# Five-step gated graph network on one core in hand-synchronised Bass: a count matrix built from sorted edges, a GRU update over column ranges, then residual and layernorm

A Trainium2 kernel in raw Bass, reviewed for correctness before it was run.

## The reference

~~~python
import numpy as np
import jax
import jax.numpy as jnp
def _softmax(x, axis=-1):
    return jax.nn.softmax(x, axis=axis)
def _gelu(x):
    return jax.nn.gelu(x, approximate=True)
def _silu(x):
    return jax.nn.silu(x)
def _sigmoid(x):
    return jax.nn.sigmoid(x)
def _layernorm(x, axis=-1, eps=1e-05):
    m = jnp.mean(x, axis=axis, keepdims=True)
    v = jnp.var(x, axis=axis, keepdims=True)
    return (x - m) / jnp.sqrt(v + eps)
def _scatter_add(tgt, idx, src, axis=0):
    return tgt.at[idx].add(src)
def _segment_sum(src, seg, n):
    return jax.ops.segment_sum(src, seg, n)
kernel_name = 'mk_gnn_resnorm_d1_gnn_r32_179265'
def setup_inputs(seed: int=0):
    np.random.seed(seed)
    _w = jnp.asarray
    def _rec_inputs():
        import jax
        import jax.numpy as jnp
        _gk = jax.random.key(seed)
        x = -0.0003713 + 1 * jax.random.normal(jax.random.fold_in(_gk, 1), (3125, 128), jnp.float32)
        src = jax.random.randint(jax.random.fold_in(_gk, 2), (50000,), 0, 3125, jnp.int32)
        dst = jax.random.randint(jax.random.fold_in(_gk, 3), (50000,), 0, 3125, jnp.int32)
        _o = jnp.argsort(dst, stable=True)
        src = src[_o]
        dst = dst[_o]
        return (x, src, dst)
    x, src, dst = _rec_inputs()
    def _L0_gnn_setup():
        import jax, jax.numpy as jnp
        import numpy as np
        N_NODES = 3125
        N_EDGES = 18750
        H = 128
        NUM_STEPS = 5
        key = jax.random.key(seed)
        ks = jax.random.split(key, 8)
        s = 0.05
        return {'x': jax.random.normal(ks[0], (N_NODES, H), dtype=jnp.float32), 'edge_index': jax.random.randint(ks[1], (2, N_EDGES), 0, N_NODES, dtype=jnp.int64), 'W_msg': jax.random.normal(ks[2], (H, H), dtype=jnp.float32) * s, 'b_msg': jax.random.normal(ks[3], (H,), dtype=jnp.float32) * s, 'W_ih': jax.random.normal(ks[4], (3 * H, H), dtype=jnp.float32) * s, 'W_hh': jax.random.normal(ks[5], (3 * H, H), dtype=jnp.float32) * s, 'b_ih': jax.random.normal(ks[6], (3 * H,), dtype=jnp.float32) * s, 'b_hh': jax.random.normal(ks[7], (3 * H,), dtype=jnp.float32) * s}
    _L0_gnn_all = _L0_gnn_setup()
    _L0_gnn_in = {k: v for k, v in _L0_gnn_all.items() if k in ('W_msg', 'b_msg', 'W_ih', 'W_hh', 'b_ih', 'b_hh')}
    del _L0_gnn_all
    return {'x': x, 'src': src, 'dst': dst, 'L0_gnn_W_msg': _L0_gnn_in['W_msg'], 'L0_gnn_b_msg': _L0_gnn_in['b_msg'], 'L0_gnn_W_ih': _L0_gnn_in['W_ih'], 'L0_gnn_W_hh': _L0_gnn_in['W_hh'], 'L0_gnn_b_ih': _L0_gnn_in['b_ih'], 'L0_gnn_b_hh': _L0_gnn_in['b_hh']}
def reference(x, src, dst, L0_gnn_W_msg, L0_gnn_b_msg, L0_gnn_W_ih, L0_gnn_W_hh, L0_gnn_b_ih, L0_gnn_b_hh):
    import jax
    import jax.numpy as jnp
    def _L0_gnn_ref(x, edge_index, W_msg, b_msg, W_ih, W_hh, b_ih, b_hh):
        import jax, jax.numpy as jnp
        import numpy as np
        N_NODES = 3125
        N_EDGES = 18750
        H = 128
        NUM_STEPS = 5
        num_nodes = x.shape[0]
        row, col = (edge_index[0], edge_index[1])
        def step(h, _):
            messages = h[col] @ W_msg.T + b_msg
            agg = jax.ops.segment_sum(messages, row, num_segments=num_nodes)
            gi = agg @ W_ih.T + b_ih
            gh = h @ W_hh.T + b_hh
            i_r, i_z, i_n = jnp.split(gi, 3, axis=-1)
            h_r, h_z, h_n = jnp.split(gh, 3, axis=-1)
            r = jax.nn.sigmoid(i_r + h_r)
            z = jax.nn.sigmoid(i_z + h_z)
            n = jnp.tanh(i_n + r * h_n)
            h_new = (1.0 - z) * n + z * h
            return (h_new, None)
        h, _ = jax.lax.scan(step, x, None, length=NUM_STEPS)
        return h
    edge_index = jnp.stack([src, dst])
    x = _layernorm(x + _L0_gnn_ref(x, edge_index, L0_gnn_W_msg, L0_gnn_b_msg, L0_gnn_W_ih, L0_gnn_W_hh, L0_gnn_b_ih, L0_gnn_b_hh), axis=-1)
    return x
_drawn_inputs = setup_inputs
def setup_inputs(seed=0):
    import zlib
    import numpy as np
    out = dict(_drawn_inputs(seed))
    spreads = {}
    factors = {}
    for name, (base, spread) in spreads.items():
        noise = np.random.default_rng([zlib.crc32(name.encode()), seed]).standard_normal(out[name].shape)
        drawn = base * np.exp(spread * noise) if base else spread * noise
        out[name] = jnp.asarray(drawn.astype(out[name].dtype))
    for name, factor in factors.items():
        out[name] = (out[name] * factor).astype(out[name].dtype)
    return out
~~~

## The kernel

A first version; none has passed the check yet.

The kernel turns the edge list into a dense on-chip matrix of edge counts, so that each step's gather and segment sum become matmuls. Edges sorted by `dst` are cut into 200 windows of 16 nodes. One-hot products form the counts, and DMAs spread them into `A`. Messages are split into three bf16 parts so that the aggregation keeps fp32 accuracy, and the GRU runs on the transposed state in eight ranges of 400 columns. The five engines overlap through counted semaphores primed with initial credits, and the last phase adds `x` and normalises.

~~~python
from contextlib import ExitStack
import numpy as np
import concourse.bass as bass
from concourse import mybir
ALU = mybir.AluOpType
ACT = mybir.ActivationFunctionType
F32 = mybir.dt.float32
F16 = mybir.dt.float16
BF16 = mybir.dt.bfloat16
I32 = mybir.dt.int32
P = 128
H = 128
STEPS = 5
EPS = 1e-5
GROUP = 16
RANGES = P // GROUP
WIN = 384
CHUNKS = WIN // P
BANKS = 8
BANK = 512
RING = 4
def gnn_kernel(nc, x, src, dst, w_msg, b_msg, w_ih, w_hh, b_ih, b_hh, out):
    N = x.shape[0]
    E = src.shape[0]
    KT = -(-N // P)
    GT = P // GROUP
    TAIL = N - (KT - 1) * P
    NG = KT * GT
    SETS = 2
    GS = NG // SETS
    RB = NG * GROUP // RANGES
    NP = RANGES * RB
    DR = 125
    DW = E // DR
    UNITS = -(-KT // 2)
    assert GS * SETS == NG and NP == NG * GROUP and NP >= N and DR * DW == E and (KT - 1) % 2 == 0
    with ExitStack() as ctx:
        def sb(name, shape, dt):
            return ctx.enter_context(nc.sbuf_tensor(name, shape, dt))
        def sem(name):
            return ctx.enter_context(nc.semaphore(name))
        A = sb("A", [P, KT, NP], F16)
        parts = sb("parts", [P, KT, 3, H], BF16)
        hT = sb("hT", [P, NP], F32)
        scratch = sb("scratch", [P, 3840], F32)
        ident = sb("ident", [P, P], F32)
        wT = sb("wT", [P, 7, P], F32)
        bmsg = sb("bmsg", [P, H], F32)
        bih = sb("bih", [P, 3], F32)
        bhh = sb("bhh", [P, 3], F32)
        brz = sb("brz", [P, 2], F32)
        ones = sb("ones", [P, 1], F32)
        small = sb("small", [P, 16], F32)
        smalli = sb("smalli", [P, 8], I32)
        flag = sb("flag", [1, 1], I32)
        PS = ctx.enter_context(nc.psum_tensor("PS", [P, BANKS, BANK], F32))
        def view(t, lo, n, dt=F32):
            size = 2 if dt in (F16, BF16) else 4
            own = 2 if t.dtype in (F16, BF16) else 4
            flat = t[:, lo // own:(lo + n * size) // own]
            return flat if dt == t.dtype else flat.bitcast(dt)
        class Flat:
            def __init__(self, ap, dt):
                self.ap, self.dtype = ap, dt
            def __getitem__(self, k):
                return self.ap[k]
        A_flat = Flat(A[:, :, :].rearrange("p k n -> p (k n)"), F16)
        parts_flat = Flat(parts[:, :, :, :].rearrange("p k t h -> p (k t h)"), BF16)
        s_flat = Flat(scratch[:, :], F32)
        at = [(KT - 5) * NP * 2]
        def prep(n, dt):
            v = view(A_flat, at[0], n, dt)
            at[0] += n * 4
            return v
        dst_rows = prep(DW, I32)
        below = prep(NG, F32)
        thr_row = prep(NG, F32)
        row_of = prep(SETS * DW, I32).rearrange("p (s w) -> p s w", s=SETS)
        win_dst = prep(SETS * WIN, I32).rearrange("p (s w) -> p s w", s=SETS)
        win_src = prep(SETS * WIN, I32).rearrange("p (s w) -> p s w", s=SETS)
        key = prep(SETS * WIN, F32).rearrange("p (s w) -> p s w", s=SETS)
        valid = prep(SETS * WIN, F32).rearrange("p (s w) -> p s w", s=SETS)
        rng = prep(SETS * WIN, F32).rearrange("p (s w) -> p s w", s=SETS)
        rowin = prep(SETS * WIN, F32).rearrange("p (s w) -> p s w", s=SETS)
        place_c, place_q = prep(WIN, I32), prep(WIN, I32)
        assert at[0] <= KT * NP * 2
        x_nodes = view(parts_flat, 0, KT * H, F32).rearrange("p (k h) -> p k h", k=KT)
        w_raw = view(s_flat, 0, 7 * P, F32).rearrange("p (g h) -> p g h", g=7)
        hot = view(parts_flat, 0, RING * CHUNKS * (P + RB), F16).rearrange(
            "p (r c w) -> p r c w", r=RING, c=CHUNKS)
        keyT = view(parts_flat, KT * H * 4, NG * CHUNKS, F32)
        rowT = view(parts_flat, KT * H * 4 + NG * CHUNKS * 4, NG * CHUNKS, F32)
        stage = view(s_flat, 0, 2 * GT * RB, F16).rearrange("p (s q r) -> p s q r", s=2, q=GT)
        iota_row = view(s_flat, 2 * GT * RB * 2, RB, F16)
        iota_key = view(s_flat, 2 * GT * RB * 2 + RB * 2, P, F16)
        at2 = [0]
        def work(n):
            v = view(s_flat, at2[0], n, F32)
            at2[0] += 4 * n
            return v
        agg = [work(RB) for _ in range(2)]
        gate_r, gate_z, pre_n, cand, diff = (work(RB) for _ in range(5))
        msg32 = [work(2 * H).rearrange("p (k h) -> p k h", k=2) for _ in range(2)]
        rest = [work(2 * H).rearrange("p (k h) -> p k h", k=2) for _ in range(2)]
        assert at2[0] <= 3840 * 4
        y = view(A_flat, 0, KT * H, F32).rearrange("p (k h) -> p k h", k=KT)
        stats = view(A_flat, KT * H * 4, KT * 6, F32).rearrange("p (k s) -> p k s", k=KT)
        mv = view(A_flat, KT * H * 4 + 1024, KT * 2, F32).rearrange("p (k s) -> p k s", k=KT)
        std = view(A_flat, KT * H * 4 + 2048, KT, F32)
        rstd = view(A_flat, KT * H * 4 + 3072, KT, F32)
        res = view(A_flat, KT * H * 4 + 4096, KT * H, F32).rearrange("p (k h) -> p k h", k=KT)
        thr_part = small[0:GS, 0:2]
        row_f = small[0:GS, 2:4]
        before = small[0:GS, 4:6]
        matched = small[0:GS, 6:8]
        start_f = small[0:GS, 8:10]
        first_dst = small[0:DR, 10:11]
        eps = small[:, 11:12]
        row_i = smalli[0:GS, 0:2]
        start_i = smalli[0:GS, 2:4]
        dst_in, x_in, w_in, b_in = (sem(n) for n in ("dst_in", "x_in", "w_in", "b_in"))
        tail_zeroed, zeroed, consts_made = sem("tail_zeroed"), sem("zeroed"), sem("consts_made")
        prep_chain = sem("prep_chain")
        below_made, rows_counted, rows_set, rows_in = (sem(n) for n in ("below_made", "rows_counted", "rows_set", "rows_in"))
        starts_set, windows_in = sem("starts_set"), [sem("windows_in0"), sem("windows_in1")]
        keys_made, keys_turned, matched_made, matched_summed, flag_set = (
            sem(n) for n in ("keys_made", "keys_turned", "matched_made", "matched_summed", "flag_set"))
        w_turned, w_kept, x_turned, x_kept = (sem(n) for n in ("w_turned", "w_kept", "x_turned", "x_kept"))
        hots_ready, counted, count_kept = sem("hots_ready"), sem("counted"), sem("count_kept")
        stored = [sem("stored0"), sem("stored1")]
        h_ready, msg_made, msg32_ready, part1_done, rest_done, part2_done, parts_ready = (
            sem(n) for n in ("h_ready", "msg_made", "msg32_ready", "part1_done", "rest_done", "part2_done", "parts_ready"))
        agg_made, agg_kept, rz_made, n_made, rz_ready, n_half, pre_ready, cand_ready, d_made, zd_made = (
            sem(n) for n in ("agg_made", "agg_kept", "rz_made", "n_made", "rz_ready", "n_half", "pre_ready",
                             "cand_ready", "d_made", "zd_made"))
        mains_over, y_zeroed, x2_in, out_turned, y_made, stats_made, mv_made, std_made, rstd_made, res_made, out_stored = (
            sem(n) for n in ("mains_over", "y_zeroed", "x2_in", "out_turned", "y_made", "stats_made", "mv_made", "std_made",
                             "rstd_made", "res_made", "out_stored"))
        def by_place(nodes, tiles):
            whole = nodes[0:(KT - 1) * P, :].rearrange("(k q c) h -> q c k h", q=GT, c=GROUP)
            pairs = [(whole[q], tiles[q:P:GT, 0:KT - 1, :]) for q in range(GT)]
            for q in range(-(-TAIL // GROUP)):
                n = min(GROUP, TAIL - q * GROUP)
                first = (KT - 1) * P + q * GROUP
                pairs.append((nodes[first:first + n, :], tiles[q:q + GT * (n - 1) + 1:GT, KT - 1, :]))
            return pairs
        dst_2d = dst.rearrange("(a b) -> a b", b=DW)
        src_2d = src.rearrange("(a b) -> a b", b=DW)
        MOVES = GT + -(-TAIL // GROUP)
        block = ctx.enter_context(nc.Block())
        @block.sync
        def _(sp):
            sp.dma_start(dst_rows[0:DR, :], dst_2d).then_inc(dst_in, 16)
            sp.wait_ge(tail_zeroed, 1)
            for nodes, places in by_place(x, x_nodes):
                sp.dma_start(places, nodes).then_inc(x_in, 16)
            sp.wait_ge(flag_set, 1)
            fast = sp.value_load(flag[0:1, 0:1], min_val=0, max_val=1)
            with sp.If(fast == 1):
                with sp.Fori(0, (KT - 1) // 2) as i:
                    for s in range(2):
                        sp.wait_ge(count_kept, i * (2 * GT) + (GT * (s + 1) + RING))
                        for r in range(RANGES):
                            sp.dma_start(
                                A[:, bass.ds(i * 2 + s, 1), r * RB:(r + 1) * RB].rearrange("p k n -> p (k n)"),
                                stage[r * GROUP:(r + 1) * GROUP, s, :, :]).then_inc(stored[s], 16)
                sp.wait_ge(count_kept, NG + RING)
                for r in range(RANGES):
                    sp.dma_start(A[:, KT - 1, r * RB:(r + 1) * RB],
                                 stage[r * GROUP:(r + 1) * GROUP, 0, :, :]).then_inc(stored[0], 16)
            with sp.Else():
                sp.wait_ge(flag_set, 1)
            sp.wait_ge(mains_over, 1)
            sp.wait_ge(y_zeroed, 1)
            for nodes, places in by_place(x, y):
                sp.dma_start(places, nodes).then_inc(x2_in, 16)
            sp.wait_ge(res_made, KT)
            for nodes, places in by_place(out, res):
                sp.dma_start(nodes, places).then_inc(out_stored, 16)
            sp.wait_ge(out_stored, 16 * MOVES)
        @block.gpsimd
        def _(pool):
            nc.gpsimd.memset(x_nodes[:, KT - 1, :], 0.0).then_inc(tail_zeroed, 1)
            nc.gpsimd.iota(thr_row[0:DR, :], pattern=[[GROUP, NG]], base=0, channel_multiplier=0,
                           allow_small_or_imprecise_dtypes=True)
            nc.gpsimd.iota(thr_part, pattern=[[GROUP * GS, SETS]], base=0, channel_multiplier=GROUP,
                           allow_small_or_imprecise_dtypes=True)
            nc.gpsimd.memset(ones[:, :], 1.0).then_inc(consts_made, 1)
            nc.gpsimd.memset(ident[:, :], 0.0).then_inc(zeroed, 1)
            pool.wait_ge(zeroed, 1)
            nc.gpsimd.affine_select(out=ident[:, :], in_=ident[:, :], compare_op=ALU.not_equal, fill=1.0,
                                    base=0, pattern=[[-1, P]], channel_multiplier=1).then_inc(consts_made, 1)
            nc.gpsimd.iota(iota_row, pattern=[[1, RB]], base=0, channel_multiplier=0,
                           allow_small_or_imprecise_dtypes=True)
            nc.gpsimd.iota(iota_key, pattern=[[1, P]], base=1, channel_multiplier=0,
                           allow_small_or_imprecise_dtypes=True)
            nc.gpsimd.memset(eps, EPS).then_inc(consts_made, 1)
            pool.wait_ge(rows_set, 1)
            for s in range(SETS):
                nc.gpsimd.indirect_dma_start(
                    out=row_of[0:GS, s, :], out_offset=None, in_=dst_2d,
                    in_offset=bass.IndirectOffsetOnAxis(ap=row_i[:, s:s + 1], axis=0)).then_inc(rows_in, 16)
            pool.wait_ge(starts_set, 1)
            for s in range(SETS):
                for data, to in ((dst_2d, win_dst), (src_2d, win_src)):
                    nc.gpsimd.indirect_dma_start(
                        out=to[0:GS, s, :], out_offset=None, in_=data,
                        in_offset=bass.IndirectOffsetOnAxis(ap=start_i[:, s:s + 1], axis=1)).then_inc(windows_in[s], 16)
            pool.wait_ge(flag_set, 1)
            fast = pool.value_load(flag[0:1, 0:1], min_val=0, max_val=1)
            with pool.If(fast == 1):
                with pool.Fori(0, STEPS) as t:
                    for u in range(UNITS):
                        k = 2 * u
                        n, w = P, min(2, KT - k)
                        pool.wait_ge(part2_done, t * UNITS + (u + 1))
                        nc.gpsimd.tensor_tensor(parts[0:n, k:k + w, 2, :], rest[u % 2][0:n, 0:w, :],
                                                parts[0:n, k:k + w, 1, :], ALU.subtract).then_inc(parts_ready, 1)
            with pool.Else():
                pool.wait_ge(flag_set, 1)
            pool.wait_ge(mains_over, 1)
            nc.gpsimd.memset(y[:, KT - 1, :], 0.0).then_inc(y_zeroed, 1)
        @block.tensor
        def _(pe):
            pe.wait_ge(consts_made, 3)
            pe.wait_ge(w_in, 48)
            for g in range(7):
                mm = pe.transpose(PS[:, 6 + g // 4, (g % 4) * P:(g % 4 + 1) * P], w_raw[:, g, :], ident[:, :])
            mm.then_inc(w_turned, 1)
            pe.wait_ge(below_made, 1)
            for s in range(SETS):
                mm = pe.matmul(PS[0:GS, 0, s:s + 1], below[0:DR, s * GS:(s + 1) * GS], ones[0:DR, :],
                               start=True, stop=True)
            mm.then_inc(rows_counted, 1)
            pe.wait_ge(x_in, 16 * MOVES)
            for k in range(KT):
                b = k // 4
                if k % 4 == 0:
                    if b >= 2:
                        pe.wait_ge(x_kept, b - 1)
                mm = pe.transpose(PS[:, 5 if b % 2 else 1, (k % 4) * P:(k % 4 + 1) * P], x_nodes[:, k, :], ident[:, :])
                if k % 4 == 3 or k == KT - 1:
                    mm.then_inc(x_turned, 1)
            pe.wait_ge(x_kept, -(-KT // 4))
            for s in range(SETS):
                pe.wait_ge(keys_made, s + 1)
                for a, t in enumerate((key, rowin)):
                    for c in range(CHUNKS):
                        mm = pe.transpose(PS[:, 1 + 2 * s + a, c * GS:(c + 1) * GS],
                                          t[0:GS, s, c * P:(c + 1) * P], ident[0:GS, 0:GS])
                mm.then_inc(keys_turned, 1)
            pe.wait_ge(matched_made, 1)
            for s in range(SETS):
                mm = pe.matmul(PS[0:1, 0, 8:9], matched[:, s:s + 1], ones[0:GS, :], start=(s == 0), stop=(s == 1))
            mm.then_inc(matched_summed, 1)
            pe.wait_ge(w_kept, 1)
            pe.wait_ge(flag_set, 1)
            fast = pe.value_load(flag[0:1, 0:1], min_val=0, max_val=1)
            with pe.If(fast == 1):
                def count(g, q):
                    pe.wait_ge(hots_ready, g + (q + 1))
                    pe.wait_ge(count_kept, g + (q + 1))
                    for c in range(CHUNKS):
                        mm = pe.matmul(PS[:, q % RING, 0:RB], hot[:, q % RING, c, 0:P], hot[:, q % RING, c, P:P + RB],
                                       start=(c == 0), stop=(c == CHUNKS - 1))
                    mm.then_inc(counted, 1)
                pe.sem_inc(counted, RING)
                with pe.Fori(0, (KT - 1) // 2) as i:
                    for q in range(2 * GT):
                        count(i * (2 * GT), q)
                for q in range(GT):
                    count((KT - 1) * GT, q)
                def gates(t, b):
                    hb = hT[:, b * RB:(b + 1) * RB]
                    gb = agg[b % 2]
                    pe.wait_ge(agg_kept, t * RANGES + (b + 1 + 2))
                    pe.wait_ge(rz_ready, t * RANGES + (b + 1))
                    for g in range(2):
                        pe.matmul(PS[:, 2 + g, 0:RB], wT[:, 3 + g, :], hb, start=True, stop=False)
                        mm = pe.matmul(PS[:, 2 + g, 0:RB], wT[:, g, :], gb, start=False, stop=True)
                    mm.then_inc(rz_made, 1)
                    pe.wait_ge(pre_ready, t * RANGES + (b + 1))
                    pe.matmul(PS[:, 4, 0:RB], wT[:, 5, :], hb, start=True, stop=True)
                    pe.matmul(PS[:, 5, 0:RB], wT[:, 2, :], gb, start=True, stop=True).then_inc(n_made, 1)
                pe.wait_ge(stored[0], 16 * RANGES * ((KT - 1) // 2 + 2))
                pe.wait_ge(stored[1], 16 * RANGES * ((KT - 1) // 2 + 1))
                with pe.Fori(0, STEPS) as t:
                    pe.wait_ge(h_ready, t * RANGES + RANGES)
                    for u in range(UNITS):
                        pe.wait_ge(msg32_ready, t * UNITS + (u + 1))
                        for k in range(2 * u, min(2 * u + 2, KT)):
                            mm = pe.matmul(PS[:, 6 + u % 2, (k % 2) * H:(k % 2 + 1) * H], hT[:, k * P:(k + 1) * P], wT[:, 6, :],
                                           start=True, stop=True)
                        mm.then_inc(msg_made, 1)
                    for b in range(RANGES):
                        pe.wait_ge(agg_kept, t * RANGES + (b + 1))
                        for k in range(KT):
                            if b == 0 and k % 2 == 0:
                                pe.wait_ge(parts_ready, t * UNITS + (k // 2 + 1 + 2))
                            if b > 0 and k == KT // 2:
                                gates(t, b - 1)
                            for j in range(3):
                                mm = pe.matmul(PS[:, b % 2, 0:RB], parts[:, k, j, :],
                                               A[:, k, b * RB:(b + 1) * RB],
                                               start=(k == 0 and j == 0), stop=(k == KT - 1 and j == 2))
                        mm.then_inc(agg_made, 1)
                    gates(t, RANGES - 1)
                pe.sem_inc(mains_over, 1)
            with pe.Else():
                pe.wait_ge(flag_set, 1)
            pe.wait_ge(h_ready, RANGES * (STEPS + 1))
            for k in range(KT):
                if k % 4 == 0 and k >= 16:
                    pe.wait_ge(y_made, k // 4 - 3)
                mm = pe.transpose(PS[:, 4 + (k // 4) % 4, (k % 4) * P:(k % 4 + 1) * P], hT[:, k * P:(k + 1) * P],
                                  ident[:, :])
                if k % 4 == 3 or k == KT - 1:
                    mm.then_inc(out_turned, 1)
        @block.scalar
        def _(act):
            act.dma_start(w_raw[:, 0:3, :], w_ih.rearrange("(g p) h -> p g h", p=P)).then_inc(w_in, 16)
            act.dma_start(w_raw[:, 3:6, :], w_hh.rearrange("(g p) h -> p g h", p=P)).then_inc(w_in, 16)
            act.dma_start(w_raw[:, 6, :], w_msg).then_inc(w_in, 16)
            act.dma_start(bmsg[:, :], b_msg.rearrange("(a h) -> a h", a=1).partition_broadcast(P)
                          if False else bass.AP(tensor=b_msg.tensor, offset=b_msg.offset, ap=[[0, P], [1, H]])
                          ).then_inc(b_in, 16)
            with nc.allow_non_contiguous_dma(reason="biases to partitions, 384 numbers each"):
                act.dma_start(bih[:, :], b_ih.rearrange("(g p) -> p g", p=P)).then_inc(b_in, 16)
                act.dma_start(bhh[:, :], b_hh.rearrange("(g p) -> p g", p=P)).then_inc(b_in, 16)
            act.wait_ge(w_turned, 1)
            nc.scalar.activation(wT[:, 0:4, :], PS[:, 6, :].rearrange("p (g h) -> p g h", g=4), ACT.Copy)
            nc.scalar.activation(wT[:, 4:7, :], PS[:, 7, 0:3 * P].rearrange("p (g h) -> p g h", g=3),
                                 ACT.Copy).then_inc(w_kept, 1)
            for b in range(-(-KT // 4)):
                n = min(4 * P, NP - 4 * b * P)
                act.wait_ge(x_turned, b + 1)
                nc.scalar.activation(hT[:, 4 * b * P:4 * b * P + n], PS[:, 5 if b % 2 else 1, 0:n],
                                     ACT.Copy).then_inc(x_kept, 1)
            act.wait_ge(consts_made, 3)
            act.wait_ge(flag_set, 1)
            fast = act.value_load(flag[0:1, 0:1], min_val=0, max_val=1)
            with act.If(fast == 1):
                def keep_count(g, s, q):
                    act.wait_ge(counted, g + (q + 1 + RING))
                    nc.scalar.activation(stage[:, s, q % GT, :], PS[:, q % RING, 0:RB], ACT.Copy).then_inc(count_kept, 1)
                act.sem_inc(count_kept, RING)
                act.sem_inc(stored[0], 16 * RANGES)
                act.sem_inc(stored[1], 16 * RANGES)
                with act.Fori(0, (KT - 1) // 2) as i:
                    for s in range(2):
                        act.wait_ge(stored[s], i * (16 * RANGES) + 16 * RANGES)
                        for q in range(s * GT, (s + 1) * GT):
                            keep_count(i * (2 * GT), s, q)
                act.wait_ge(stored[0], 16 * RANGES * ((KT - 1) // 2 + 1))
                for q in range(GT):
                    keep_count((KT - 1) * GT, 0, q)
                act.wait_ge(stored[0], 16 * RANGES * ((KT - 1) // 2 + 2))
                act.wait_ge(stored[1], 16 * RANGES * ((KT - 1) // 2 + 1))
                act.sem_inc(agg_kept, 2)
                act.sem_inc(rz_ready, 1)
                act.sem_inc(h_ready, RANGES)
                def part(t, u, j):
                    k = 2 * u
                    n, w = P, min(2, KT - k)
                    if j == 0:
                        act.wait_ge(msg32_ready, t * UNITS + (u + 1 + 2))
                        nc.scalar.activation(parts[0:n, k:k + w, 0, :], msg32[u % 2][0:n, 0:w, :],
                                             ACT.Copy).then_inc(part1_done, 1)
                    else:
                        act.wait_ge(rest_done, t * UNITS + (u + 1 + 2))
                        nc.scalar.activation(parts[0:n, k:k + w, 1, :], rest[u % 2][0:n, 0:w, :],
                                             ACT.Copy).then_inc(part2_done, 1)
                with act.Fori(0, STEPS) as t:
                    part(t, 0, 0)
                    for u in range(UNITS):
                        if u + 1 < UNITS:
                            part(t, u + 1, 0)
                        part(t, u, 1)
                    for b in range(RANGES):
                        c = t * RANGES
                        act.wait_ge(agg_made, c + (b + 1))
                        act.wait_ge(n_made, c + (b + 1))
                        nc.scalar.activation(agg[b % 2], PS[:, b % 2, 0:RB], ACT.Copy).then_inc(agg_kept, 1)
                        act.wait_ge(rz_made, c + (b + 1))
                        act.wait_ge(h_ready, c + (RANGES + b))
                        nc.scalar.activation(gate_r, PS[:, 2, 0:RB], ACT.Sigmoid, bias=brz[:, 0:1])
                        nc.scalar.activation(gate_z, PS[:, 3, 0:RB], ACT.Sigmoid, bias=brz[:, 1:2]).then_inc(rz_ready, 1)
                        act.wait_ge(pre_ready, c + (b + 2))
                        nc.scalar.activation(cand, pre_n, ACT.Tanh, bias=bih[:, 2:3]).then_inc(cand_ready, 1)
            with act.Else():
                act.wait_ge(flag_set, 1)
            act.wait_ge(mv_made, KT)
            nc.scalar.activation(std[:, :], mv[:, :, 1], ACT.Sqrt, bias=eps).then_inc(std_made, 1)
        @block.vector
        def _(dve):
            order = [0]
            def link(ins):
                order[0] += 1
                ins.then_inc(prep_chain, 1)
                dve.wait_ge(prep_chain, order[0])
            dve.wait_ge(dst_in, 16)
            link(nc.vector.tensor_copy(first_dst, dst_rows[0:DR, 0:1]))
            dve.wait_ge(consts_made, 1)
            nc.vector.tensor_scalar(below[0:DR, :], thr_row[0:DR, :], first_dst, None, ALU.is_gt).then_inc(below_made, 1)
            dve.wait_ge(rows_counted, 1)
            link(nc.vector.tensor_scalar(row_f, PS[0:GS, 0, 0:SETS], -1.0, 0.0, ALU.add, ALU.max))
            nc.vector.tensor_copy(row_i, row_f).then_inc(rows_set, 1)
            dve.wait_ge(b_in, 48)
            nc.vector.tensor_tensor(brz[:, :], bih[:, 0:2], bhh[:, 0:2], ALU.add)
            dve.wait_ge(rows_in, 32)
            for s in range(SETS):
                last = nc.vector.tensor_scalar(key[0:GS, :, :].rearrange("p s w -> p (s w)")[:, 0:DW], row_of[0:GS, s, :],
                                               thr_part[:, s:s + 1], 0.0, ALU.is_lt, ALU.add,
                                               accum_out=before[:, s:s + 1])
                link(last)
            link(nc.vector.scalar_tensor_tensor(out=start_f, in0=row_f, scalar=float(DW), in1=before,
                                                op0=ALU.mult, op1=ALU.add))
            nc.vector.tensor_scalar(start_i, start_f, float(E - WIN), None, ALU.min).then_inc(starts_set, 1)
            for s in range(SETS):
                d, r, k, v, a, w = (t[0:GS, s, :] for t in (win_dst, win_src, key, valid, rng, rowin))
                r2, r3 = place_c[0:GS, :], place_q[0:GS, :]
                dve.wait_ge(windows_in[s], 32)
                link(nc.vector.tensor_scalar(k, d, thr_part[:, s:s + 1], None, ALU.subtract))
                link(nc.vector.tensor_scalar(v, k, 0.0, None, ALU.is_ge))
                link(nc.vector.scalar_tensor_tensor(out=v, in0=k, scalar=float(GROUP), in1=v, op0=ALU.is_lt,
                                                    op1=ALU.mult, accum_out=matched[:, s:s + 1]))
                link(nc.vector.tensor_scalar(r2, r, GROUP - 1, None, ALU.bitwise_and))
                link(nc.vector.tensor_scalar(r3, r, 4, GT - 1, ALU.logical_shift_right, ALU.bitwise_and))
                link(nc.vector.scalar_tensor_tensor(out=w, in0=r2, scalar=float(GT - 1), in1=r, op0=ALU.mult, op1=ALU.add))
                link(nc.vector.scalar_tensor_tensor(out=w, in0=r3, scalar=-float(GROUP - 1), in1=w, op0=ALU.mult,
                                                    op1=ALU.add))
                link(nc.vector.tensor_scalar(a, w, float(RB), None, ALU.is_ge))
                for m in range(2, RANGES):
                    link(nc.vector.scalar_tensor_tensor(out=a, in0=w, scalar=float(m * RB), in1=a,
                                                        op0=ALU.is_ge, op1=ALU.add))
                link(nc.vector.scalar_tensor_tensor(out=w, in0=a, scalar=-float(RB), in1=w, op0=ALU.mult, op1=ALU.add))
                link(nc.vector.scalar_tensor_tensor(out=k, in0=a, scalar=float(GROUP), in1=k, op0=ALU.mult, op1=ALU.add))
                last = nc.vector.scalar_tensor_tensor(out=k, in0=k, scalar=1.0, in1=v, op0=ALU.add, op1=ALU.mult)
                last.then_inc(keys_made, 1)
                dve.wait_ge(keys_made, s + 1)
            nc.vector.tensor_copy(matched, matched).then_inc(matched_made, 1)
            for s in range(SETS):
                dve.wait_ge(keys_turned, s + 1)
                for a, t in enumerate((keyT, rowT)):
                    last = nc.vector.tensor_copy(
                        t[:, s * GS * CHUNKS:(s + 1) * GS * CHUNKS].rearrange("p (g c) -> p c g", c=CHUNKS),
                        PS[:, 1 + 2 * s + a, 0:CHUNKS * GS].rearrange("p (c g) -> p c g", c=CHUNKS))
            link(last)
            dve.wait_ge(matched_summed, 1)
            nc.vector.tensor_scalar(flag[0:1, 0:1], PS[0:1, 0, 8:9], float(E), None, ALU.is_equal).then_inc(flag_set, 1)
            dve.wait_ge(x_kept, -(-KT // 4))
            dve.wait_ge(consts_made, 3)
            dve.wait_ge(flag_set, 1)
            fast = dve.value_load(flag[0:1, 0:1], min_val=0, max_val=1)
            with dve.If(fast == 1):
                def one_hots(g, q):
                    dve.wait_ge(counted, g + (q + 1))
                    for c in range(CHUNKS):
                        o = q * CHUNKS + c
                        col = bass.ds(g * CHUNKS + o, 1)
                        nc.vector.tensor_scalar(hot[:, q % RING, c, 0:P], iota_key, keyT[:, col], None, ALU.is_equal)
                        last = nc.vector.tensor_scalar(hot[:, q % RING, c, P:P + RB], iota_row, rowT[:, col], None,
                                                       ALU.is_equal)
                    last.then_inc(hots_ready, 1)
                with dve.Fori(0, (KT - 1) // 2) as i:
                    for q in range(2 * GT):
                        one_hots(i * (2 * GT), q)
                for q in range(GT):
                    one_hots((KT - 1) * GT, q)
                dve.sem_inc(msg32_ready, 2)
                dve.sem_inc(parts_ready, 2)
                dve.sem_inc(n_made, 2)
                dve.sem_inc(rest_done, 2)
                dve.sem_inc(pre_ready, 1)
                def message(t, u):
                    k = 2 * u
                    n, w = P, min(2, KT - k)
                    dve.wait_ge(msg_made, t * UNITS + (u + 1))
                    dve.wait_ge(rest_done, t * UNITS + (u + 1))
                    nc.vector.tensor_tensor(msg32[u % 2][0:n, 0:w, :],
                                            PS[0:n, 6 + u % 2, 0:w * H].rearrange("p (k h) -> p k h", k=w),
                                            bmsg[0:n, :].unsqueeze(1).to_broadcast([n, w, H]),
                                            ALU.add).then_inc(msg32_ready, 1)
                with dve.Fori(0, STEPS) as t:
                    message(t, 0)
                    for u in range(UNITS):
                        k = 2 * u
                        n, w = P, min(2, KT - k)
                        if u + 1 < UNITS:
                            message(t, u + 1)
                        dve.wait_ge(part1_done, t * UNITS + (u + 1))
                        dve.wait_ge(parts_ready, t * UNITS + (u + 1))
                        nc.vector.tensor_tensor(rest[u % 2][0:n, 0:w, :], msg32[u % 2][0:n, 0:w, :],
                                                parts[0:n, k:k + w, 0, :], ALU.subtract).then_inc(rest_done, 1)
                    for b in range(RANGES):
                        c = t * RANGES
                        hb = hT[:, b * RB:(b + 1) * RB]
                        dve.wait_ge(n_made, c + (b + 1 + 2))
                        dve.wait_ge(rz_ready, c + (b + 2))
                        nc.vector.scalar_tensor_tensor(out=pre_n, in0=PS[:, 4, 0:RB], scalar=bhh[:, 2:3], in1=gate_r,
                                                       op0=ALU.add, op1=ALU.mult).then_inc(n_half, 1)
                        dve.wait_ge(n_half, c + (b + 1))
                        nc.vector.tensor_tensor(pre_n, PS[:, 5, 0:RB], pre_n, ALU.add).then_inc(pre_ready, 1)
                        dve.wait_ge(cand_ready, c + (b + 1))
                        nc.vector.tensor_tensor(diff, hb, cand, ALU.subtract).then_inc(d_made, 1)
                        dve.wait_ge(d_made, c + (b + 1))
                        nc.vector.tensor_tensor(diff, gate_z, diff, ALU.mult).then_inc(zd_made, 1)
                        dve.wait_ge(zd_made, c + (b + 1))
                        nc.vector.tensor_tensor(hb, cand, diff, ALU.add).then_inc(h_ready, 1)
            with dve.Else():
                dve.wait_ge(flag_set, 1)
            dve.wait_ge(x2_in, 16 * MOVES)
            for g in range(-(-KT // 4)):
                w = min(4, KT - 4 * g)
                n = P
                dve.wait_ge(out_turned, g + 1)
                nc.vector.tensor_tensor(y[0:n, 4 * g:4 * g + w, :], y[0:n, 4 * g:4 * g + w, :],
                                        PS[0:n, 4 + g % 4, 0:w * P].rearrange("p (k h) -> p k h", k=w),
                                        ALU.add).then_inc(y_made, 1)
                dve.wait_ge(y_made, g + 1)
                for k in range(4 * g, 4 * g + w):
                    nc.vector.bn_stats(stats[0:n, k, :], y[0:n, k, :]).then_inc(stats_made, 1)
            for k in range(KT):
                n = P
                dve.wait_ge(stats_made, k + 1)
                nc.vector.bn_aggr(mv[0:n, k, :], stats[0:n, k, :]).then_inc(mv_made, 1)
            dve.wait_ge(std_made, 1)
            nc.vector.reciprocal(rstd[:, :], std[:, :]).then_inc(rstd_made, 1)
            dve.wait_ge(rstd_made, 1)
            for k in range(KT):
                n = P
                nc.vector.tensor_scalar(res[0:n, k, :], y[0:n, k, :], mv[0:n, k, 0:1], rstd[0:n, k:k + 1],
                                        ALU.subtract, ALU.mult).then_inc(res_made, 1)
_INS = ['x', 'src', 'dst', 'L0_gnn_W_msg', 'L0_gnn_b_msg', 'L0_gnn_W_ih', 'L0_gnn_W_hh', 'L0_gnn_b_ih', 'L0_gnn_b_hh']
def build(inputs):
    import numpy as _np
    import concourse.bacc as _bacc
    from concourse import mybir as _mybir
    nc = _bacc.Bacc("TRN2", target_bir_lowering=False, num_devices=1)
    arrays, args = {}, []
    for name in _INS:
        a = _np.ascontiguousarray(inputs[name])
        arrays[f"in_{name}"] = a
        args.append(nc.dram_tensor(f"in_{name}", a.shape, _mybir.dt.from_np(a.dtype), kind="ExternalInput").ap())
    args.append(nc.dram_tensor("out", inputs['x'].shape, _mybir.dt.float32, kind="ExternalOutput").ap())
    gnn_kernel(nc, *args)
    return nc, arrays
def kernel(**inputs):
    from concourse.bass_utils import run_bass_kernel_spmd as _run
    nc, arrays = build(inputs)
    r = _run(nc, [arrays], core_ids=[0])
    return r.results[0]["out"]
~~~

## The check

The check is the build for the chip, then a run in the instruction-level simulator with its race detector on. The run must end, and the outputs must be finite and agree with the reference within bounds. The ways it can end:

A. it passes
B. a data race: two accesses to the same memory (SBUF, PSUM or DRAM) that nothing orders, a PSUM bank conflict among them
C. a semaphore race: a wait that different increments can meet, or an increment or clear that is not ordered with a wait and can change what the wait sees
D. deadlock or hang: instructions wait on each other for ever, whether the build finds the cycle, the simulator stops, or the run times out
E. NaN or inf turns up in an output or on the way
F. wrong values: finite, but they differ from the reference by more than the check allows
G. a read of memory that was never written or still holds another tile's data, or an access out of bounds
H. the build refuses the kernel: no space, an operand or instruction that the hardware rules do not allow, or a check of the builder such as low-precision accumulation
I. the chip stops the program with an error

## The review, before the run

Sizes: KT=25, NG=200, GS=100, RB=400, NP=3200, UNITS=13, MOVES=12.

**Space.** `A` 160000, `parts` 19200, `hT` 12800 and `scratch` 15360 bytes, plus about 4.9 KB of small tensors, make roughly 212.2 KB against about 212,800 usable. It is tight but fits. Views fit too: prep ends at 155904 of 160000, `rest` at 15296 of 15360, `rowT` at 17600 of 19200.

**Windows.** `row_f` is max(count-1, 0), and `start_f` is row*400+before. That is the first edge with dst at or above the threshold, including before=400. The clamp to 49616 is masked by `valid`. A group holds about 256 edges with deviation 16, so 384 is ample. `matched` sums to 50000 and the flag is 1. This matters because the `Else` arms compute nothing and `h_ready` would then never reach 48.

**Layout.** Place is n+7c-15q, which matches `tiles[q:P:GT]`. The store reads `stage` as (c,q,col) and lands on partition c*8+q. Since `row` is `src`, `A[dst, src]` is the right orientation. Key 0 marks invalid edges and `iota_key` starts at 1. Iota values up to 399 are exact in fp16.

**Count phase.**
- `count_kept` and `counted` start at 4, so a wait for q+1 means use q-4 is over, for both the bank and the `hot` slot.
- `stored[0]` reaches 128·14 and `stored[1]` 128·13, as PE and ACT wait. Only eight DMAs per semaphore are in flight. ACT's priming precedes any store, because SP first needs `count_kept`.
- `hot` overlays `x_nodes`; DVE waits for `x_kept` 7 first.
- Prep scratch in tiles 20 to 24 of `A` is dead before the first store, through `flag_set`.

**Step phase.**
- UNITS is odd, so units 12 and 0 of the next step share bank 6, `msg32[0]` and `rest[0]`. The two-deep credits alone do not cover that. PE's `h_ready` wait covers the bank and `msg32`. For `rest`, PE waited for `parts_ready` 15 at k=24, and the next `msg_made` follows.
- Banks 0/1: `agg_kept` ≥ b+1 with 2 primed means copy b-2 is done. `agg[b % 2]` is protected by `n_made`.
- Banks 2/3 are protected by `rz_ready`, and 4/5 by `pre_ready`. The interleaved `gates` leave the open accumulation's bank alone.
- `hb` is overwritten only after `n_made`, so its matmul readers are finished. `gate_r`, `gate_z` and `cand` are protected by ACT's `h_ready` wait.
- Semaphores raised by two engines (`n_made`, `parts_ready`, `h_ready`) have the priming ordered before the other engine's first increment.
- No cycle found: `gates(b-1)` runs in range b at k=12 and needs only `agg_kept`, `rz_ready` and `pre_ready` from earlier ranges.

**End.** `mains_over` is a bare `sem_inc`, but the last `gates` waited for ACT's copy of range 7, so every read of `A` is complete before `y` overlays it. Output banks 4 to 7 are reused only after `y_made`. Tail rows are zeroed before the x loads, so padding is finite.

**DVE same-engine reads.** Prep uses `link`; later stages wait on their own counters. PSUM is only one input of any vector op.

**Numerics.** Counts are exact, three bf16 parts carry about 24 bits, and the other matmuls are fp32. The blend is n+z(h-n), and variance is bn_aggr's plus eps, as in the reference.

**Least trust.** First, the gather with `axis=1` on a [125,400] view: indices reach 49616, so it relies on a flat offset with unit coefficient and no limit at 400. Second, the store from [16,8,400] to [128,400], which needs the DMA to accept unequal shapes with equal counts. Third, the bf16 by fp16 matmul. All three look deliberate, and nothing shown forbids them.

Chances: A 0.63, B 0.07, C 0.05, D 0.05, E 0.01, F 0.04, G 0.04, H 0.10, I 0.01.

Forecast: A.

## The result

The version passed the check.

## Why

The run ended with finite, matching output and a clean race detector. No earlier try or run with a part left out is shown, so the line-by-line reasons below come from reading.

**The fast arm ran.** PE's final phase begins with `pe.wait_ge(h_ready, RANGES * (STEPS + 1))`, which is 48. The `Else` arms raise neither `h_ready` nor `mains_over`, so with `flag` at 0 this wait could not be met. The run ended, so `matched` summed to 50000 and every edge fell in its window. Together with the correct values, this settles the doubtful gather with `axis=1`: the simulator treats the index as a flat element offset. Start offsets computed with `is_ge` in place of `is_gt` in `below` could lose edges tied across a row boundary, and the kernel would then hang.

**Count ring.** The credits are 4. PE waits for `count_kept` at `g + (q + 1)`, so bank `q % RING` is written only after ACT copied use q-4. ACT waits for `counted` at `g + (q + 1 + RING)`, which demands the matmuls of use q itself. Without `+ RING` there, credits alone would let ACT read an unfinished bank.

**Stage reuse.** `act.wait_ge(stored[s], i * (16 * RANGES) + 16 * RANGES)` passes on the credit in trip 0. In trip 1 it needs 256, which is the credit plus the eight stores of trip 0. Dropping it would let ACT overwrite `stage` under a DMA still reading it. The totals are 128·14 and 128·13, exactly what PE and ACT wait for before the step loop.

**Odd UNITS.** Unit 12 of one step and unit 0 of the next share bank 6, `msg32[0]` and `rest[0]`. For the next step's unit 0, a credit wait such as `msg32_ready` at `t * UNITS + (u + 1)` proves only units 0 to 11 of the step before. The missing unit is covered by `pe.wait_ge(h_ready, t * RANGES + RANGES)`. From the second step on, reaching that value needs the aggregation of the step before. In any step t the first range's aggregation waits at k=24 for `parts_ready` of 13t+15, meaning all 13 units of step t.

**Scratch overlays.** `msg32` and `rest` cover bytes 11200 to 15296, over the end of `stage`, `iota_row` (12800) and `iota_key` (13600). DVE writes `msg32` only after `msg_made`. PE raises that after both `stored` waits and after the `hots_ready` counts of every one-hot.

**Gates.** `pe.wait_ge(agg_kept, t * RANGES + (b + 1 + 2))` requires the copy of range b itself. Without the `+ 2`, the credits would admit PE to `agg` before ACT filled it.

**Reuse of `A` for the tail.** The last `gates` waits for all eight copies of the final step. Each copy waited for `agg_made`, so no matmul still reads `A` when `mains_over` rises.

**Numerics and layout.** The place is n + 7c − 15q in both the x loads and the column arithmetic. Counts are exact in fp16, and three bf16 parts keep the message close to fp32.

**Not settled.** Which waits are redundant is not run. The `stored` waits on PE and ACT, for example, seem to cover each other. Other seeds, and a window holding more than 384 edges, are also not run.

## On a chip

The ScalarE page of the Trainium skill says `Sigmoid`, `Tanh` and `Sqrt` are table splines with error budgets, loosest for `Sqrt`; nothing shown gives the margin against the reference on silicon. Nothing shown tells whether a chip treats the flat `axis=1` gather offsets and the bf16 by fp16 matmul as the simulator did.

## The review in hindsight

The forecast was right. The deciding step was turning primed semaphores into statements about real work done, such as "a wait for q+1 means use q-4 is over". From there the review looked for the place where the credits fall one short. It found it at "UNITS is odd, so units 12 and 0 of the next step share bank 6", and it closed the gap with the `h_ready` wait and `parts_ready` at k=24.

It also saw that the `Else` arms never raise `h_ready` to 48. That makes the end of the run evidence about the window search.

One real gap is that it checked the sizes of the `scratch` views but not every overlap in time. `iota_row` and `iota_key` lie under `msg32[1]` and `rest[0]`, and the review never said what orders the last one-hot reads before the first message write. The code answers it through `hots_ready`, PE's order and `msg_made`.

The three places it trusted least were builder and simulator behaviour that no line of the kernel could close. It was fair to carry them as probability, and the pass closes them for the simulator only.

## What to carry to other kernels

When semaphores are primed with credits, restate every wait as "credits plus this many real completions" and check the first trip, the last trip and the step from one outer trip to the next. Where a two-slot buffer meets an odd trip count and its slot index restarts each outer trip, the last and first uses share a slot, so look for a separate ordering that covers the use the credits miss. Where several views share one block of memory, list their byte ranges and name the wait that ends one lifetime before the next begins.
